# A change to a kernel

A Trainium2 kernel in raw Bass. Each change is traced through the code before it is run; then its result is given, and at the end why.

## The inputs

The reference program's inputs, by name, type and shape:

~~~text
x: float32 [8, 2048, 64]
adj: int32 [2048, 2048]
L0_gnn_W_w: float32 [64, 64]
L0_gnn_W_b: float32 [64]
L0_gnn_a: float32 [128, 2048]
L1_gnn_Wh: float32 [4, 64, 64]
L1_gnn_bh: float32 [4, 64]
L1_gnn_Wo: float32 [64, 256]
L1_gnn_bo: float32 [64]
L1_gnn_gamma: float32 [64]
L1_gnn_beta: float32 [64]
~~~

## The kernel

This version passes the check below. Parts that the changes do not touch are left out, as marked.

~~~python
from contextlib import ExitStack, contextmanager
import concourse.bass as bass
from concourse import mybir
ALU = mybir.AluOpType
ACT = mybir.ActivationFunctionType
AX = mybir.AxisListType
F32 = mybir.dt.float32
F16 = mybir.dt.float16
BF16 = mybir.dt.bfloat16
I32 = mybir.dt.int32
U32 = mybir.dt.uint32
P = 128
B, N, D = 8, 2048, 64
H = 4
NT = N // P
BD = B * D
BANK = 512
SCALE = 32768.0
MASKED_SCORE = 1e16
EPS = 1e-5
LAYER1 = B * H
INSTANCES = LAYER1 + B
OPERAND_DMAS = 6
G = 4
UNITS = B * NT // G
FINISH_STEPS = 42
FLUSH = 5
HALF = NT // 2 * D
def build(nc, x, adj, w0, b0, a, wh, bh, wo, bo, gamma, beta, out):
    ctx = ExitStack()
    with ctx:
        def sb(name, shape, dt):
            return ctx.enter_context(nc.sbuf_tensor(name, shape, dt))
        def dram(name, shape, dt):
            return nc.dram_tensor(name, shape, dt, kind="Internal").ap()
        made = {}
        def sem(name):
            if name not in made:
                made[name] = ctx.enter_context(nc.semaphore(name))
            return made[name]
# ... lines 41 to 46 left out
        ident = sb("ident", [P, P], F32)
        ident16 = sb("ident16", [P, P], BF16)
# ... lines 49 to 58 left out
        q_head = operands[:, 0]
        q_tail = operands[:, 1]
        k_both = operands[:, 2]
        v_parts = sb("v_parts", [P, 2, NT * P], F16)
        scores = sb("scores", [P, 2, N], F32)
        probs = sb("probs", [P, 2, N], F32)
        probsT = sb("probsT", [P, 2, 2, 4, BANK], F16)
        probsT_hi, probsT_lo = probsT[:, 0], probsT[:, 1]
        mask_slot = sb("mask_slot", [P, 2, N], BF16)
        outs = sb("outs", [P, 2, NT * D], F32)
# ... lines 69 to 71 left out
        neg_max = sb("neg_max", [P, 2], F32)
# ... lines 73 to 81 left out
        h32 = mask_slot[:, :, :].rearrange("p u n -> p (u n)").bitcast(F32)
        aT = probsT[:, 1].rearrange("p a k n -> p (a k n)").bitcast(F32).rearrange("p (t f) -> p t f", t=NT)
        a_work = (work, h32.rearrange("p (k n) -> p k n", k=4))
        w_nat = scratch[:, 0:7 * D]
        small = sb("small", [P, 4, NT], F32)
        stats = sb("stats", [P, 3, NT // 2], F32)
        turned = probsT[:, :, :, :, :].rearrange("p a b k n -> p a (b k n)")
        full = turned[:, :, 0:3 * 2 * BANK].bitcast(F32).rearrange("p u (k n) -> p u k n", k=3)
        lead = turned[:, :, 0:3 * 2 * BANK].bitcast(BF16).rearrange("p u (k n w) -> p u k n w", k=3, w=2)[:, :, :, :, 1]
        last_hi = turned[:, :, 3 * 2 * BANK:3 * 2 * BANK + BANK]
        rest = mask_slot[:, :, :].bitcast(F16).rearrange("p u (k n) -> p u k n", k=4)
        ps = ctx.enter_context(nc.psum_tensor("ps", [P, 8, BANK], F32))
        block = ctx.enter_context(nc.Block())
        def pair(ap):
            return ap.rearrange("p (b c) -> p b c", c=D)
        def attention(first, last, eng, step, peeled=2):
            def apart(instance, parity, tiles, fresh):
                for t in tiles:
                    def tile(lag, t=t):
                        if t >= lag:
                            return parity, t - lag
                        return None if fresh else (1 - parity, NT + t - lag)
                    step((instance - LAYER1) * NT + t, t % 2, instance, t, parity, tile)
            def head(instance, parity, fresh=False):
                apart(instance, parity, range(2), fresh)
            def body(instance, parity, fresh=False):
                apart(instance, parity, range(2, peeled), fresh)
                with strided(eng, peeled, NT, 2) as t:
                    for u in range(2):
                        step((instance - LAYER1) * NT + t + u, u, instance, t + u, parity, lambda lag: (parity, t + u - lag))
# ... lines 112 to 121 left out
        def unrolled(eng, step):
            def run(i, p, fresh=False):
                for t in range(NT):
                    def back(lag, t=t):
                        if t >= lag:
                            return i, p, t - lag
                        return None if fresh else (i - 1, 1 - p, NT + t - lag)
                    step(i * NT + t, i, t, p, back)
            run(0, 0, True)
            with eng.Fori(0, LAYER1 // 2 - 1) as r:
                run(r * 2 + 1, 1)
                run(r * 2 + 2, 0)
            run(LAYER1 - 1, 1)
            for t in range(NT, NT + FLUSH):
                step((LAYER1 - 1) * NT + t, LAYER1, t, 0, lambda lag: (LAYER1 - 1, 1, t - lag) if t - lag < NT else None)
        @contextmanager
        def strided(eng, first, end, by):
            with eng.Fori(first // by, end // by) as i:
                yield i * by
        def col(ap, i, w=1):
            return ap[:, i * w:(i + 1) * w] if isinstance(i, int) else ap[:, bass.ts(i, w)]
        def gate(eng, name):
            eng.sem_inc(sem(f"{name}_gate"), 1)
        def since(eng, s, n):
            if not (isinstance(n, int) and n <= 0):
                eng.wait_ge(s, n)
        def stage16(buffer, u, at, n):
            return buffer[:, u, at // 2:(at + n) // 2].bitcast(F16)
        def x_parts(u):
            return stage16(scores, u, 0, G * P).rearrange("p (s k c) -> p s k c", s=G, k=2)
        def xT_parts(u):
            return stage16(scores, u, G * P, G * P)
        def z_in(u):
            return stage16(scores, u, 0, H * G * P)
        def zT_parts(u):
            return stage16(scores, u, H * G * P // 2 * 2, H * G * P)
        def h_parts(u):
            return stage16(probs, u, 0, H * G * P)
        def hT_parts(u):
            return stage16(probs, u, H * G * P, H * G * P)
        def banks16(bank, n):
            return ps[:, bank:bank + n, :].rearrange("p a n -> p (a n)").bitcast(F16)
        def outs_free(eng, instance):
            since(eng, sem("outs_taken"), instance - 1)
        def units(eng, step):
            step(0, 0)
            step(1, 1)
            with strided(eng, 2, UNITS - 2, 2) as k:
                for u in range(2):
                    step(k + u, u)
            step(UNITS - 2, 0)
            step(UNITS - 1, 1)
        def within(k):
            return not isinstance(k, int) or 0 <= k < UNITS
        ones16 = k_both[:, 1, 0:P]
        TURN_BANK = (4, 5, 6, 5)
        BANK_OF = ((4, 5, 6, 4), (6, 5, 4, 6))
        MIDDLE = (5, 4)
        PLACE = ((0, 1, 2), (0, 2, 1))
        def out_slot(tt):
            return ps[:, 7, tt % 8 * D:(tt % 8 + 1) * D]
        def value_sum(u):
            return scores[:, u, N // 2:N]
        def value_parts(u):
            return outs[:, u, :].bitcast(F16)
        def products(u):
            return ps[:, 2 + 2 * u:4 + 2 * u, :].rearrange("p a n -> p (a n)").rearrange("p (s h d) -> p s h d", s=G, h=H)
        def by_tiles(parts, part):
            return parts.rearrange("p (h s k d) -> p s h k d", h=H, s=G, k=2)[:, :, :, part, :]
        def tile_part(u, part):
            return h_parts(u)[:, 0:G * P].rearrange("p (s k d) -> p s k d", s=G, k=2)[:, :, part, :]
        def stores(k, u):
            return (k - u) * 8
        def half_x1(c):
            return col(xs, c, HALF)
        def half_out(b, half):
            return out[b].rearrange("(p t) c -> p (t c)", t=NT)[:, half * HALF:(half + 1) * HALF]
        def finish(eng, c, u, half, name):
            last = name == "last"
            n = 1 if last else c + 1
# ... lines 202 to 205 left out
            def grid(ap):
                return ap.rearrange("p (t c) -> p t c", c=D)
            def over_features(ap):
                return ap.rearrange("p (t o) -> p t o", o=1).to_broadcast([P, NT // 2, D])
            def row(k):
                return rows[:, k:k + 1, :].to_broadcast([P, NT // 2, D])
            steps = []
            def then(instruction):
                steps.append(1)
                instruction.then_inc(sem(f"{name}_step"), 1)
                eng.wait_ge(sem(f"{name}_step"), len(steps) if last else c * FINISH_STEPS + len(steps))
                gate(eng, name)
            def signal(what, instruction, n):
                instruction.then_inc(sem(f"{name}_{what}"), 1)
                eng.wait_ge(sem(f"{name}_{what}"), n)
                gate(eng, name)
            def total(v, k):
                if last:
                    then(eng.tensor_reduce(stats[:, k, :], grid(v), AX.X, ALU.add))
                    return
                w, v, s = D // 2, grid(v), grid(squares)
                while w:
                    o = s[:, :, 0:w] if w > 1 else stats[:, k, :].rearrange("p (t o) -> p t o", o=1)
                    then(eng.tensor_tensor(o, v[:, :, 0:w], v[:, :, w:2 * w], ALU.add))
                    v, w = s, w // 2
# ... lines 231 to 258 left out
        def _(sp):
# ... lines 260 to 271 left out
            def load_adj(t, u):
                sp.dma_start(adj_slot[:, u, :],
                             adj.rearrange("(p t) m -> p (t m)", t=NT)[:, bass.ts(t, N)]).then_inc(sem(f"adj_loaded{u}"), 16)
# ... lines 275 to 300 left out
            def load_part(i, parity, k):
                s = sem(f"operands{parity}")
                if k == 5:
                    sp.dma_start(v_parts[:, parity, :], h_d[:, i, :] if isinstance(i, int) else h_d[:, bass.ds(i, 1), :]).then_inc(s, 16)
                    return
                to, half, part, rows_ = ((q_head, 0, 0, D), (q_tail, 0, 1, D), (k_both, 0, 0, P), (q_head, 1, 0, D), (q_tail, 1, 1, D))[k]
                at = i * P + part * D
                sp.dma_start(to[half * D:half * D + rows_, parity, :],
                             hT_d[at:at + rows_, :] if isinstance(i, int) else hT_d[bass.ds(at, rows_), :]).then_inc(s, 16)
            for i in range(2):
                for k in range(OPERAND_DMAS):
                    load_part(i, i, k)
            def step(g, u, instance, t, parity, tile):
                if t is None:
                    return
                if not (isinstance(g, int) and g == 0):
                    sp.wait_ge(sem("l2_masked1"), g)
                    gate(sp, "sp")
                sp.dma_start(mask_slot[:, 1 - u, :], col(mask, (t + 1) % NT, N)).then_inc(sem(f"mask_staged{1 - u}"), 16)
                k = t - 2 if isinstance(t, int) else OPERAND_DMAS
                if 0 <= k < OPERAND_DMAS and more(instance):
# ... lines 322 to 325 left out
            def more(instance):
                return not isinstance(instance, int) or instance not in (0, LAYER1 - 1, LAYER1, INSTANCES - 1)
            def store_z(i):
                sp.wait_ge(sem("outs_taken"), i + 1)
                gate(sp, "sp")
                sp.dma_start(z_d[:, i, :] if isinstance(i, int) else z_d[:, bass.ds(i, 1), :], z_parts).then_inc(sem("z_stored"), 16)
            def layer1_step(g, i, t, p, back):
                if t == 3 and not isinstance(i, int):
                    sp.wait_ge(sem("weighed"), i * NT)
                    gate(sp, "sp")
                    for k in range(OPERAND_DMAS):
                        load_part(i + 1, 1 - p, k)
                if t == 5 and not (isinstance(i, int) and i == 0):
                    store_z(i - 1)
            unrolled(sp, layer1_step)
            store_z(LAYER1 - 1)
            sp.wait_ge(sem("z_stored"), 16 * LAYER1)
            def load_z(b, j):
                sp.dma_start(z_in(j % 2).rearrange("p (h n) -> p h n", h=H),
                             z_d[:, b * H:(b + 1) * H, j * G * P:(j + 1) * G * P] if isinstance(b, int) else
                             z_d[:, bass.ts(b, H), j * G * P:(j + 1) * G * P]).then_inc(sem(f"z_in{j % 2}"), 16)
# ... lines 347 to 369 left out
            for i in range(2):
                for k in range(OPERAND_DMAS):
                    load_part(LAYER1 + i, i, k)
            sp.dma_start(mask_slot[:, 0, :], mask[:, 0:N]).then_inc(sem("mask_staged0"), 16)
            attention(LAYER1, INSTANCES, sp, step, 2 + OPERAND_DMAS)
            sp.wait_ge(sem("mask_staged0"), 16 * (B * NT // 2 + 1))
# ... lines 376 to 379 left out
        def _(pool):
# ... lines 381 to 390 left out
            pool.tensor_copy(ident16[:, :], ident[:, :]).then_inc(sem("pool_const"), 1)
            pool.tensor_copy(ident_h[:, :], ident[:, :]).then_inc(sem("pool_const"), 1)
            pool.wait_ge(sem("x_loaded"), 16 * B)
            with strided(pool, 0, NT, 2) as t:
# ... lines 395 to 405 left out
            def part_step(k, u):
                since(pool, sem("p1_xT"), k - 1)
                gate(pool, "pool")
                x1 = col(xs, k, G * D).rearrange("p (s c) -> p s c", s=G)
                pool.tensor_copy(x_parts(u)[:, :, 0, :], x1).then_inc(sem("x1_hi"), 1)
                pool.wait_ge(sem("x1_hi"), k + 1)
                gate(pool, "pool")
                pool.tensor_tensor(x_parts(u)[:, :, 1, :], x1, x_parts(u)[:, :, 0, :], ALU.subtract).then_inc(sem("x1_lo"), 1)
            def value_step(k, u):
                pool.wait_ge(sem("p1_value"), k + 1)
                gate(pool, "pool")
                since(pool, sem(f"h_stored{u}"), stores(k, u))
                gate(pool, "pool")
                v = value_sum(u).rearrange("p (s h d) -> p s h d", s=G, h=H)
                pool.tensor_copy(by_tiles(value_parts(u), 0), v).then_inc(sem("p1_value_hi"), 1)
                pool.wait_ge(sem("p1_value_hi"), k + 1)
                gate(pool, "pool")
                pool.tensor_tensor(by_tiles(value_parts(u), 1), v, by_tiles(value_parts(u), 0), ALU.subtract).then_inc(sem("p1_value_lo"), 1)
            def p1_step(k, u):
                part_step(k, u)
                if within(k - 2):
                    value_step(k - 2, u)
            units(pool, p1_step)
            value_step(UNITS - 2, 0)
            value_step(UNITS - 1, 1)
            def remainder(q, place, u, g, source):
                pool.wait_ge(sem(source), g - 1)
                gate(pool, "pool")
                if q == 0:
                    since(pool, sem("weighed"), g - 3)
                    gate(pool, "pool")
                pool.tensor_tensor(rest[:, u, q, :], full[:, u, place, :], lead[:, u, place, :], ALU.subtract).then_inc(sem(f"part_lo{q}"), 1)
            def split_z(i, p, k):
                n = i * 4 + k + 1
                z = outs[:, p, k * 4 * D:(k + 1) * 4 * D].rearrange("p (t d) -> p t d", t=4)
                parts = z_parts.rearrange("p (t k d) -> p t k d", t=NT, k=2)[:, k * 4:(k + 1) * 4]
                inverses = row_inv[:, p, k * 4:(k + 1) * 4].rearrange("p (t o) -> p t o", o=1).to_broadcast([P, 4, D])
                pool.wait_ge(sem("z_leaky"), n)
                gate(pool, "pool")
                pool.wait_ge(sem("inverse"), n)
                gate(pool, "pool")
                pool.tensor_tensor(z, z, inverses, ALU.mult).then_inc(sem("z_scaled"), 1)
                pool.wait_ge(sem("z_scaled"), n)
                gate(pool, "pool")
                if k == 0:
                    since(pool, sem("z_stored"), i * 16)
                    gate(pool, "pool")
                pool.tensor_copy(parts[:, :, 0, :], z).then_inc(sem("z_hi"), 1)
                pool.wait_ge(sem("z_hi"), n)
                gate(pool, "pool")
                pool.tensor_tensor(parts[:, :, 1, :], z, parts[:, :, 0, :], ALU.subtract).then_inc(sem("outs_taken" if k == 3 else "z_lo"), 1)
            def layer1_step(g, i, t, p, back):
                u = t % 2
                if back(2):
                    remainder(0, 0, u, g, "first_copied")
                    remainder(1, PLACE[u][1], u, g, "mid_copied")
                    remainder(2, PLACE[u][2], u, g, "mid_copied")
                if back(5) and back(5)[2] % 4 == 3:
                    split_z(back(5)[0], back(5)[1], back(5)[2] // 4)
            unrolled(pool, layer1_step)
            def half_batch(b, u, half):
                c = 2 * b + half
                pool.wait_ge(sem("l2_out_copied"), b * NT + (half + 1) * (NT // 2))
                pool.wait_ge(sem("l2_inverse"), b * NT + (half + 1) * (NT // 2))
                gate(pool, "pool")
                finish(pool, c, u, half, "f")
                pool.dma_start(half_out(b, half), half_x1(c)).then_inc(sem("out_stored"), 16)
            pool.wait_ge(sem("z_stored"), 16 * LAYER1)
            with strided(pool, 0, B - 2, 2) as b:
# ... lines 475 to 485 left out
        def _(pe):
# ... lines 487 to 525 left out
                    def products(t, hi, lo, start, stop):
                        for j in range(4):
                            m = mask[:, bass.ds(t * N + (sweep + u) * (4 * P) + j * P, P)]
                            pe.matmul(ps[:, 4 * u + j, :], m, hi, start=start, stop=False)
                            last = pe.matmul(ps[:, 4 * u + j, :], m, lo, start=False, stop=stop)
                        return last
# ... lines 532 to 538 left out
            def turn_x1(k, u):
                since(pe, sem("x1_lo"), k + 1)
                since(pe, sem("p1_xT_copied"), k - 1)
                for s in range(G):
                    last = pe.transpose(banks16(u, 1)[:, s * P:(s + 1) * P],
                                        x_parts(u).rearrange("p s k c -> p s (k c)")[:, s, :], ident_h[:, :])
                last.then_inc(sem("p1_xT"), 1)
            def turn_h(k, u):
                pe.wait_ge(sem("p1_lo"), k + 1)
                since(pe, sem("p1_hT_a"), k)
                since(pe, sem("p1_hT_b"), k)
                for c in range(H * G):
                    last = pe.transpose(banks16(6, 2)[:, c * P:(c + 1) * P], h_parts(u)[:, c * P:(c + 1) * P], ident_h[:, :])
                last.then_inc(sem("p1_hT"), 1)
            def p1_step(k, u):
                pe.wait_ge(sem("p1_xT_copied"), k + 1)
                since(pe, sem("p1_lo"), k - 1)
                for s in range(G):
                    o = ps[:, 2 + 2 * u + s // 2, (s % 2) * H * D:(s % 2 + 1) * H * D]
                    for part in range(2):
                        last = pe.matmul(o, xT_parts(u)[:, s * P:(s + 1) * P], w16[:, 0, part, :], start=(part == 0), stop=(part == 1))
                last.then_inc(sem("p1_h"), 1)
                if within(k + 1):
                    turn_x1(k + 1, 1 - u)
                if within(k - 1):
                    turn_h(k - 1, 1 - u)
# ... lines 565 to 569 left out
                def half(c):
                    since(pe, sem(f"l2_masked{c}"), g)
                    for q in range(2):
                        o = ps[:, 2 * c + q, :]
                        w = slice((2 * c + q) * BANK, (2 * c + q + 1) * BANK)
                        k = col(k_both[:, parity], t, P)
                        pe.matmul(o, k, q_head[:, parity, w], start=True, stop=False)
                        last = pe.matmul(o, k, q_tail[:, parity, w], start=False, stop=True)
                    last.then_inc(sem(f"l2_scores{c}"), 1)
                new, old = tile(1), tile(2)
                def turn(q, slot):
                    for j in range(4):
                        c = 4 * q + j
                        last = pe.matmul(ps[:, TURN_BANK[q], j * P:(j + 1) * P], probs[:, slot, c * P:(c + 1) * P], ident[:, :],
                                         start=(j == 0), stop=(j == 3), is_transpose=True, skip_group_check=True)
                    last.then_inc(sem(f"l2_turned{q}"), 1)
                def weigh(q, lag):
                    pe.wait_ge(sem(f"l2_part_lo{q}"), g - lag + 1)
                    slot, held = (u - lag) % 2, tile(lag)[0]
                    for j in range(4):
                        c = 4 * q + j
                        w, v, v_tail = slice(j * P, (j + 1) * P), slice(c * P, c * P + D), slice(c * P + D, (c + 1) * P)
                        hi, lo = probsT_hi[:, slot, q, w], probsT_lo[:, slot, q, w]
                        pe.matmul(ps[:, 7, 0:D], hi, v_parts[:, held, v], start=(c == 0), stop=False)
                        pe.matmul(ps[:, 7, 0:D], hi, v_parts[:, held, v_tail], start=False, stop=False)
                        last = pe.matmul(ps[:, 7, 0:D], lo, v_parts[:, held, v], start=False, stop=(c == NT - 1))
                    return last
# ... lines 597 to 621 left out
            def layer1_step(g, i, t, p, back):
                u = t % 2
                live = t < NT
                turning = back(2)
                if live and t == 0:
                    pe.wait_ge(sem(f"operands{p}"), (i - p) * (8 * OPERAND_DMAS) + 16 * OPERAND_DMAS)
                for c in range(2):
                    if live:
                        since(pe, sem(f"masked{c}"), g)
                        for b in (2 * c, 2 * c + 1):
                            w = slice(b * BANK, (b + 1) * BANK)
                            for rows_ in (q_head, q_tail):
                                scored = pe.matmul(ps[:, b, :], k_both[:, p, t * P:(t + 1) * P], rows_[:, p, w],
                                                   start=(rows_ is q_head), stop=(rows_ is q_tail))
                        scored.then_inc(sem(f"scores{c}"), 1)
                    for b in (2 * c, 2 * c + 1):
                        if not turning:
                            continue
                        if b == 0:
                            pe.wait_ge(sem("exp_done"), g - 1)
                            since(pe, sem("mid_copied"), g - 2)
                        if b == 2:
                            since(pe, sem("part_lo3"), g - 2)
                        if b == 3:
                            pe.wait_ge(sem("first_copied"), g - 1)
                        for j in range(4):
                            key = (4 * b + j) * P
                            flipped = pe.matmul(ps[:, BANK_OF[u][b], j * P:(j + 1) * P], probs[:, u, key:key + P], ident[:, :],
                                                start=(j == 0), stop=(j == 3), is_transpose=True, skip_group_check=True)
                        flipped.then_inc(sem(f"turned{b}"), 1)
                if back(3):
                    old, held, tt = back(3)
                    if tt % 4 == 0:
                        since(pe, sem("out_copied"), old * 4 + tt // 4)
                    for q in range(4):
                        pe.wait_ge(sem(f"part_lo{q}"), g - 2)
                        for j in range(4):
                            w, c = slice(j * P, (j + 1) * P), 4 * q + j
                            v, v_tail = slice(c * P, c * P + D), slice(c * P + D, (c + 1) * P)
                            hi = last_hi[:, 1 - u, w] if q == 3 else lead[:, 1 - u, PLACE[1 - u][q], w]
                            pe.matmul(out_slot(tt), hi, v_parts[:, held, v], start=(c == 0), stop=False)
                            pe.matmul(out_slot(tt), hi, v_parts[:, held, v_tail], start=False, stop=False)
                            added = pe.matmul(out_slot(tt), rest[:, 1 - u, q, w], v_parts[:, held, v], start=False, stop=(c == NT - 1))
                    added.then_inc(sem("weighed"), 1)
            unrolled(pe, layer1_step)
            def turn_z(k, u):
                pe.wait_ge(sem(f"z_in{u}"), (k - u) * 8 + 16)
                since(pe, sem("p2_zT_a"), k - 1)
                since(pe, sem("p2_zT_b"), k - 1)
                for c in range(H * G):
                    last = pe.transpose(banks16(2 * u, 2)[:, c * P:(c + 1) * P], z_in(u)[:, c * P:(c + 1) * P], ident_h[:, :])
                last.then_inc(sem("p2_zT"), 1)
            def turn_h2(k, u):
                pe.wait_ge(sem("p2_lo"), k + 1)
                since(pe, sem("p2_hT"), k - 1)
                for s in range(G):
                    last = pe.transpose(banks16(6 + u, 1)[:, s * P:(s + 1) * P], h_parts(u)[:, s * P:(s + 1) * P], ident_h[:, :])
                last.then_inc(sem("p2_turned"), 1)
# ... lines 680 to 699 left out
        def _(act):
            act.wait_ge(sem("a_turned"), 4)
            for q in range(4):
                act.copy(aT[:, 4 * q:4 * q + 4, :], ps[:, 2 + q, :].rearrange("p (j n) -> p j n", j=4)).then_inc(sem("a_copied"), 1)
            with strided(act, 0, NT, 2) as t:
                for u in range(2):
# ... lines 706 to 717 left out
            def copy_xT(k, u):
                act.wait_ge(sem("p1_xT"), k + 1)
                since(act, sem("p1_h"), k - 1)
                act.copy(xT_parts(u), banks16(u, 1)[:, 0:G * P]).then_inc(sem("p1_xT_copied"), 1)
            def copy_hT(k, u):
                act.wait_ge(sem("p1_hT"), k + 1)
                since(act, sem(f"hT_stored{u}"), stores(k, u))
                act.copy(hT_parts(u)[:, 0:2 * G * P], banks16(6, 1)).then_inc(sem("p1_hT_a"), 1)
            def p1_step(k, u):
                act.wait_ge(sem("p1_h"), k + 1)
                since(act, sem("p1_hT"), k - 1)
                since(act, sem(f"h_stored{u}"), stores(k, u))
                act.copy(by_tiles(h_parts(u), 0), products(u)).then_inc(sem("p1_hi"), 1)
                if within(k + 1):
                    copy_xT(k + 1, 1 - u)
                if within(k - 1):
                    copy_hT(k - 1, 1 - u)
# ... lines 735 to 737 left out
            def step(g, u, instance, t, parity, tile):
                if isinstance(t, int) and t == 2:
                    outs_free(act, instance)
                if tile(1):
# ... lines 742 to 744 left out
                    act.activation(probs[:, 1 - u, :], scores[:, 1 - u, :], ACT.Exp, bias=neg_max[:, 1 - u:2 - u], scale=-1.0,
                                   accum_out=col(row_sum[:, old], tt)).then_inc(sem("l2_exp_done"), 1)
                def head(q, slot, n):
                    act.wait_ge(sem(f"l2_turned{q}"), n)
                    act.activation(probsT_hi[:, slot, q, :], ps[:, TURN_BANK[q], :], ACT.Copy, scale=SCALE).then_inc(sem(f"l2_part_hi{q}"), 1)
                if tile(2):
                    head(3, u, g - 1)
                if tile(1):
                    head(0, 1 - u, g)
                if tile(3):
                    old, tt = tile(3)
                    act.wait_ge(sem("l2_weighed"), g - 2)
                    act.activation(col(outs[:, old], tt, D), ps[:, 7, 0:D], ACT.Copy, scale=1.0 / SCALE).then_inc(sem("l2_out_copied"), 1)
                if tile(1):
                    head(1, 1 - u, g)
                    head(2, 1 - u, g)
            def layer1_step(g, i, t, p, back):
                u = t % 2
                if back(1):
                    old, held, tt = back(1)
                    act.wait_ge(sem("masked1"), g)
                    since(act, sem("turned3"), g - 2)
                    act.activation(probs[:, 1 - u, :], scores[:, 1 - u, :], ACT.Exp, bias=neg_max[:, 1 - u:2 - u], scale=-1.0,
                                   accum_out=row_sum[:, held, tt:tt + 1]).then_inc(sem("exp_done"), 1)
                if back(4) and back(4)[2] % 4 == 3:
                    old, held, tt = back(4)
                    k = tt // 4
                    act.wait_ge(sem("weighed"), g - 3)
                    act.activation(outs[:, held, k * 4 * D:(k + 1) * 4 * D], ps[:, 7, k % 2 * 4 * D:(k % 2 + 1) * 4 * D], ACT.Copy,
                                   scale=1.0 / SCALE).then_inc(sem("out_copied"), 1)
                if back(2):
                    since(act, sem("weighed"), g - 3)
                    act.wait_ge(sem("turned2"), g - 1)
                    act.activation(full[:, u, 1:3, :], ps[:, MIDDLE[u]:MIDDLE[u] + 2, :], ACT.Copy, scale=SCALE).then_inc(sem("mid_copied"), 1)
                    act.wait_ge(sem("turned3"), g - 1)
                    act.activation(last_hi[:, u, :], ps[:, BANK_OF[u][3], :], ACT.Copy, scale=SCALE).then_inc(sem("part_hi3"), 1)
            unrolled(act, layer1_step)
            def copy_zT(k, u):
                act.wait_ge(sem("p2_zT"), k + 1)
                since(act, sem("p2_h"), k - 1)
                act.copy(zT_parts(u)[:, 0:2 * G * P], banks16(2 * u, 1)).then_inc(sem("p2_zT_a"), 1)
            def p2_step(k, u):
                act.wait_ge(sem("p2_h"), k + 1)
                since(act, sem("p2_turned"), k - 1)
                since(act, sem(f"h2_stored{u}"), stores(k, u))
                act.copy(tile_part(u, 0), ps[:, 4 + u, 0:G * D].rearrange("p (s d) -> p s d", s=G)).then_inc(sem("p2_hi"), 1)
                if within(k + 1):
                    copy_zT(k + 1, 1 - u)
                if within(k - 1):
                    copy_h2T(k - 1, 1 - u)
            def copy_h2T(k, u):
                act.wait_ge(sem("p2_turned"), k + 1)
                since(act, sem(f"h2T_stored{u}"), stores(k, u))
                act.copy(hT_parts(u)[:, 0:G * P], banks16(6 + u, 1)[:, 0:G * P]).then_inc(sem("p2_hT"), 1)
            copy_zT(0, 0)
            units(act, p2_step)
# ... lines 801 to 803 left out
        def _(dve):
# ... lines 805 to 839 left out
            def over(ap):
                return ap.rearrange("p (b o) -> p b o", o=1).to_broadcast([P, B, D])
# ... lines 842 to 890 left out
            def copy_hT(k, u):
                dve.wait_ge(sem("p1_hT"), k + 1)
                since(dve, sem(f"hT_stored{u}"), stores(k, u))
                dve.tensor_copy(hT_parts(u)[:, 2 * G * P:4 * G * P], banks16(7, 1)).then_inc(sem("p1_hT_b"), 1)
            def p1_step(k, u):
                dve.wait_ge(sem("p1_hi"), k + 1)
                since(dve, sem("p1_value_lo"), k - 1)
                dve.tensor_tensor(value_sum(u).rearrange("p (s h d) -> p s h d", s=G, h=H), products(u),
                                  bh_rows[:, :, :].rearrange("p (o h) d -> p o h d", o=1).to_broadcast([P, G, H, D]),
                                  ALU.add).then_inc(sem("p1_value"), 1)
                dve.tensor_tensor(by_tiles(h_parts(u), 1), products(u), by_tiles(h_parts(u), 0), ALU.subtract).then_inc(sem("p1_lo"), 1)
                if within(k - 1):
                    copy_hT(k - 1, 1 - u)
            units(dve, p1_step)
            copy_hT(UNITS - 1, 1)
            def step(g, u, instance, t, parity, tile):
                def masked(c):
                    dve.wait_ge(sem(f"l2_scores{c}"), g + 1)
                    if c == 1:
# ... lines 910 to 916 left out
                    dve.tensor_tensor_reduce(scores[:, u, w], ps[:, 2 * c:2 * c + 2, :].rearrange("p a n -> p (a n)"), mask_slot[:, u, w],
                                             -1.0, start, ALU.add, ALU.min,
                                             (neg_max0 if c == 0 else neg_max)[:, u:u + 1]).then_inc(sem(f"l2_masked{c}"), 1)
                def remainder(q, slot, n):
                    dve.wait_ge(sem(f"l2_part_hi{q}"), n)
                    dve.scalar_tensor_tensor(probsT_lo[:, slot, q, :], ps[:, TURN_BANK[q], :], SCALE, probsT_hi[:, slot, q, :],
                                             ALU.mult, ALU.subtract).then_inc(sem(f"l2_part_lo{q}"), 1)
                if t is not None:
                    masked(0)
# ... lines 926 to 934 left out
                if tile(1):
                    new, tt = tile(1)
                    dve.wait_ge(sem("l2_exp_done"), g)
                    dve.reciprocal(col(row_inv[:, new], tt), col(row_sum[:, new], tt)).then_inc(sem("l2_inverse"), 1)
            def layer1_step(g, i, t, p, back):
                u = t % 2
                if back(2):
                    dve.wait_ge(sem("turned0"), g - 1)
                    since(dve, sem("weighed"), g - 3)
                    dve.tensor_scalar(full[:, u, 0, :], ps[:, BANK_OF[u][0], :], SCALE, None, ALU.mult).then_inc(sem("first_copied"), 1)
                for c in range(2):
                    if t < NT:
                        dve.wait_ge(sem(f"scores{c}"), g + 1)
                        if c == 0:
                            since(dve, sem("exp_done"), g - 1)
                        else:
                            dve.wait_ge(sem("masked0"), g + 1)
                        gate(dve, "dve")
                        w = slice(c * 2 * BANK, (c + 1) * 2 * BANK)
                        start = 3.0e38 if c == 0 else neg_max0[:, u:u + 1]
                        dve.tensor_tensor_reduce(scores[:, u, w], ps[:, 2 * c:2 * c + 2, :].rearrange("p a n -> p (a n)"),
                                                 mask[:, t * N + c * 2 * BANK:t * N + (c + 1) * 2 * BANK], -1.0, start, ALU.add, ALU.min,
                                                 (neg_max0 if c == 0 else neg_max)[:, u:u + 1]).then_inc(sem(f"masked{c}"), 1)
                if back(5) and back(5)[2] % 4 == 3:
                    old, held, tt = back(5)
                    k = tt // 4
                    dve.wait_ge(sem("out_copied"), old * 4 + k + 1)
                    four = outs[:, held, k * 4 * D:(k + 1) * 4 * D]
                    dve.scalar_tensor_tensor(four, four, 0.2, four, ALU.mult, ALU.max).then_inc(sem("z_leaky"), 1)
                if back(2):
                    dve.wait_ge(sem("part_hi3"), g - 1)
                    dve.scalar_tensor_tensor(rest[:, u, 3, :], ps[:, BANK_OF[u][3], :], SCALE, last_hi[:, u, :],
                                             ALU.mult, ALU.subtract).then_inc(sem("part_lo3"), 1)
                    old, held, tt = back(2)
                    if tt % 4 == 3:
                        dve.wait_ge(sem("exp_done"), g - 1)
                        dve.reciprocal(row_inv[:, held, tt - 3:tt + 1], row_sum[:, held, tt - 3:tt + 1]).then_inc(sem("inverse"), 1)
            dve.wait_ge(sem("mask_ready"), NT)
            unrolled(dve, layer1_step)
            def copy_zT(k, u):
                dve.wait_ge(sem("p2_zT"), k + 1)
                since(dve, sem("p2_h"), k - 1)
                dve.tensor_copy(zT_parts(u)[:, 2 * G * P:4 * G * P], banks16(2 * u + 1, 1)).then_inc(sem("p2_zT_b"), 1)
            def p2_step(k, u):
                dve.wait_ge(sem("p2_hi"), k + 1)
                dve.tensor_tensor(tile_part(u, 1), ps[:, 4 + u, 0:G * D].rearrange("p (s d) -> p s d", s=G), tile_part(u, 0),
                                  ALU.subtract).then_inc(sem("p2_lo"), 1)
                if within(k + 1):
                    copy_zT(k + 1, 1 - u)
# ... lines 984 to 990 left out
_INS = ['x', 'adj', 'L0_gnn_W_w', 'L0_gnn_W_b', 'L0_gnn_a', 'L1_gnn_Wh', 'L1_gnn_bh', 'L1_gnn_Wo', 'L1_gnn_bo',
        'L1_gnn_gamma', 'L1_gnn_beta']
def kernel(**inputs):
# ... lines 994 to 999 left out
    for name in _INS:
        v = _np.ascontiguousarray(inputs[name])
        arrays[f"in_{name}"] = v
        args.append(nc.dram_tensor(f"in_{name}", v.shape, _mybir.dt.from_np(v.dtype), kind="ExternalInput").ap())
    args.append(nc.dram_tensor("out_0", (B, N, D), F32, kind="ExternalOutput").ap())
# ... lines 1005 to 1008 left out
~~~

## The check

Each version is built for the chip and then run in the instruction-level simulator with its race detector on. The run must end, and the outputs must be finite and agree with the reference within bounds. A version can fail by a data race, a semaphore race, a deadlock, NaN or inf, wrong values, a read of memory that it has not written, or a refusal by the build. The simulator fills memory that was never written with NaN and refuses most reads of bytes that still belong to an earlier tile. The race detector takes semaphore waits and drains, with what follows from them, as order. Queue order serves between TensorE's matmuls and transposes, except in the row-tile case below; on another engine it does not order a compute instruction's write after an earlier compute instruction's read, whatever the distance. It also counts as data races, when nothing orders them, two engines on one PSUM bank and 32-partition quadrant, reads included; two matmuls from different row tiles of one tiling mode into one bank and quadrant; and two Pool instructions in which different Q7 cores both read or both write the same 16 partitions, the cores being counted from each operand's start partition. A wait on an engine's compute instruction covers its earlier compute instructions. Most reads of SBUF or PSUM bytes last written under another tensor's name are refused, padding included.

## Change 1, to the kernel above

~~~diff
--- before.py
+++ after.py
@@ -25,6 +25,8 @@
 UNITS = B * NT // G
 FINISH_STEPS = 42
 FLUSH = 5
+LOG_SCALE = 10.397207708399179
+OWN = 3 * BANK
 HALF = NT // 2 * D
 def build(nc, x, adj, w0, b0, a, wh, bh, wo, bo, gamma, beta, out):
     ctx = ExitStack()
@@ -85,11 +87,11 @@
         w_nat = scratch[:, 0:7 * D]
         small = sb("small", [P, 4, NT], F32)
         stats = sb("stats", [P, 3, NT // 2], F32)
-        turned = probsT[:, :, :, :, :].rearrange("p a b k n -> p a (b k n)")
-        full = turned[:, :, 0:3 * 2 * BANK].bitcast(F32).rearrange("p u (k n) -> p u k n", k=3)
-        lead = turned[:, :, 0:3 * 2 * BANK].bitcast(BF16).rearrange("p u (k n w) -> p u k n w", k=3, w=2)[:, :, :, :, 1]
-        last_hi = turned[:, :, 3 * 2 * BANK:3 * 2 * BANK + BANK]
-        rest = mask_slot[:, :, :].bitcast(F16).rearrange("p u (k n) -> p u k n", k=4)
+        high = probs[:, :, :].rearrange("p u n -> p (u n)").bitcast(BF16).rearrange("p (u n w) -> p u n w", u=2, w=2)[:, :, :, 1]
+        highT = probsT[:, 0].rearrange("p u k n -> p u (k n)").bitcast(BF16)
+        lowT = probsT[:, 1].rearrange("p u k n -> p u (k n)")
+        low = mask_slot[:, :, :].bitcast(F16)
+        shifted_max = sb("shifted_max", [P, 2], F32)
         ps = ctx.enter_context(nc.psum_tensor("ps", [P, 8, BANK], F32))
         block = ctx.enter_context(nc.Block())
         def pair(ap):
@@ -175,11 +177,12 @@
             return not isinstance(k, int) or 0 <= k < UNITS
         ones16 = k_both[:, 1, 0:P]
         TURN_BANK = (4, 5, 6, 5)
-        BANK_OF = ((4, 5, 6, 4), (6, 5, 4, 6))
-        MIDDLE = (5, 4)
-        PLACE = ((0, 1, 2), (0, 2, 1))
+        def high_bank(half):
+            return ps[:, 4 + half, :].bitcast(BF16)
+        def turns(g, u):
+            return (g - u) * 8 + 16
         def out_slot(tt):
-            return ps[:, 7, tt % 8 * D:(tt % 8 + 1) * D]
+            return ps[:, 6 + tt // 4 % 2, tt % 4 * D:(tt % 4 + 1) * D]
         def value_sum(u):
             return scores[:, u, N // 2:N]
         def value_parts(u):
@@ -337,6 +340,14 @@
                         load_part(i + 1, 1 - p, k)
                 if t == 5 and not (isinstance(i, int) and i == 0):
                     store_z(i - 1)
+                if back(2):
+                    sp.wait_ge(sem("low_head"), g - 1)
+                    gate(sp, "sp")
+                    sp.wait_ge(sem("low_rest"), g - 1)
+                    gate(sp, "sp")
+                    since(sp, sem("weighed"), g - 3)
+                    gate(sp, "sp")
+                    sp.dma_start_transpose(lowT[:, t % 2, :].rearrange("p (c q) -> p c q", q=P), low[:, t % 2, :]).then_inc(sem(f"low_turned{t % 2}"), 16)
             unrolled(sp, layer1_step)
             store_z(LAYER1 - 1)
             sp.wait_ge(sem("z_stored"), 16 * LAYER1)
@@ -428,13 +439,6 @@
             units(pool, p1_step)
             value_step(UNITS - 2, 0)
             value_step(UNITS - 1, 1)
-            def remainder(q, place, u, g, source):
-                pool.wait_ge(sem(source), g - 1)
-                gate(pool, "pool")
-                if q == 0:
-                    since(pool, sem("weighed"), g - 3)
-                    gate(pool, "pool")
-                pool.tensor_tensor(rest[:, u, q, :], full[:, u, place, :], lead[:, u, place, :], ALU.subtract).then_inc(sem(f"part_lo{q}"), 1)
             def split_z(i, p, k):
                 n = i * 4 + k + 1
                 z = outs[:, p, k * 4 * D:(k + 1) * 4 * D].rearrange("p (t d) -> p t d", t=4)
@@ -455,11 +459,14 @@
                 gate(pool, "pool")
                 pool.tensor_tensor(parts[:, :, 1, :], z, parts[:, :, 0, :], ALU.subtract).then_inc(sem("outs_taken" if k == 3 else "z_lo"), 1)
             def layer1_step(g, i, t, p, back):
-                u = t % 2
-                if back(2):
-                    remainder(0, 0, u, g, "first_copied")
-                    remainder(1, PLACE[u][1], u, g, "mid_copied")
-                    remainder(2, PLACE[u][2], u, g, "mid_copied")
+                u = 1 - t % 2
+                if back(1):
+                    pool.wait_ge(sem("exp_done"), g)
+                    gate(pool, "pool")
+                    if back(3):
+                        pool.wait_ge(sem(f"low_turned{u}"), turns(g - 3, u))
+                        gate(pool, "pool")
+                    pool.tensor_tensor(low[:, u, N - OWN:N], probs[:, u, N - OWN:N], high[:, u, N - OWN:N], ALU.subtract).then_inc(sem("low_rest"), 1)
                 if back(5) and back(5)[2] % 4 == 3:
                     split_z(back(5)[0], back(5)[1], back(5)[2] // 4)
             unrolled(pool, layer1_step)
@@ -625,44 +632,40 @@
                 turning = back(2)
                 if live and t == 0:
                     pe.wait_ge(sem(f"operands{p}"), (i - p) * (8 * OPERAND_DMAS) + 16 * OPERAND_DMAS)
-                for c in range(2):
+                if back(4):
+                    old, held, tt = back(4)
+                    pe.wait_ge(sem(f"low_turned{u}"), turns(g - 4, u))
+                    for c in range(NT):
+                        added = pe.matmul(out_slot(tt), lowT[:, u, c * P:(c + 1) * P], v_parts[:, held, c * P:c * P + D],
+                                          start=False, stop=(c == NT - 1))
+                    added.then_inc(sem("weighed"), 1)
+                for half in range(2):
                     if live:
-                        since(pe, sem(f"masked{c}"), g)
-                        for b in (2 * c, 2 * c + 1):
+                        since(pe, sem(f"masked{half}"), g)
+                        for b in (2 * half, 2 * half + 1):
                             w = slice(b * BANK, (b + 1) * BANK)
-                            for rows_ in (q_head, q_tail):
-                                scored = pe.matmul(ps[:, b, :], k_both[:, p, t * P:(t + 1) * P], rows_[:, p, w],
-                                                   start=(rows_ is q_head), stop=(rows_ is q_tail))
-                        scored.then_inc(sem(f"scores{c}"), 1)
-                    for b in (2 * c, 2 * c + 1):
-                        if not turning:
-                            continue
-                        if b == 0:
+                            pe.matmul(ps[:, b, :], k_both[:, p, t * P:(t + 1) * P], q_head[:, p, w], start=True, stop=False)
+                            scored = pe.matmul(ps[:, b, :], k_both[:, p, t * P:(t + 1) * P], q_tail[:, p, w], start=False, stop=True)
+                        scored.then_inc(sem(f"scores{half}"), 1)
+                    if turning:
+                        if half == 0:
                             pe.wait_ge(sem("exp_done"), g - 1)
-                            since(pe, sem("mid_copied"), g - 2)
-                        if b == 2:
-                            since(pe, sem("part_lo3"), g - 2)
-                        if b == 3:
-                            pe.wait_ge(sem("first_copied"), g - 1)
-                        for j in range(4):
-                            key = (4 * b + j) * P
-                            flipped = pe.matmul(ps[:, BANK_OF[u][b], j * P:(j + 1) * P], probs[:, u, key:key + P], ident[:, :],
-                                                start=(j == 0), stop=(j == 3), is_transpose=True, skip_group_check=True)
-                        flipped.then_inc(sem(f"turned{b}"), 1)
+                        since(pe, sem(f"high_copied{half}"), g - 2)
+                        for j in range(8):
+                            key = (8 * half + j) * P
+                            flipped = pe.transpose(high_bank(half)[:, j * P:(j + 1) * P], high[:, u, key:key + P], ident16[:, :])
+                        flipped.then_inc(sem(f"turned{half}"), 1)
                 if back(3):
                     old, held, tt = back(3)
                     if tt % 4 == 0:
-                        since(pe, sem("out_copied"), old * 4 + tt // 4)
-                    for q in range(4):
-                        pe.wait_ge(sem(f"part_lo{q}"), g - 2)
-                        for j in range(4):
-                            w, c = slice(j * P, (j + 1) * P), 4 * q + j
-                            v, v_tail = slice(c * P, c * P + D), slice(c * P + D, (c + 1) * P)
-                            hi = last_hi[:, 1 - u, w] if q == 3 else lead[:, 1 - u, PLACE[1 - u][q], w]
-                            pe.matmul(out_slot(tt), hi, v_parts[:, held, v], start=(c == 0), stop=False)
-                            pe.matmul(out_slot(tt), hi, v_parts[:, held, v_tail], start=False, stop=False)
-                            added = pe.matmul(out_slot(tt), rest[:, 1 - u, q, w], v_parts[:, held, v], start=False, stop=(c == NT - 1))
-                    added.then_inc(sem("weighed"), 1)
+                        since(pe, sem("out_copied"), old * 4 + tt // 4 - 1)
+                    for c in range(NT):
+                        if c % 8 == 0:
+                            pe.wait_ge(sem(f"high_copied{c // 8}"), g - 2)
+                        w = highT[:, 1 - u, c * P:(c + 1) * P]
+                        pe.matmul(out_slot(tt), w, v_parts[:, held, c * P:c * P + D], start=(c == 0), stop=False)
+                        added = pe.matmul(out_slot(tt), w, v_parts[:, held, c * P + D:(c + 1) * P], start=False, stop=False)
+                    added.then_inc(sem("high_weighed"), 1)
             unrolled(pe, layer1_step)
             def turn_z(k, u):
                 pe.wait_ge(sem(f"z_in{u}"), (k - u) * 8 + 16)
@@ -762,22 +765,21 @@
                 u = t % 2
                 if back(1):
                     old, held, tt = back(1)
-                    act.wait_ge(sem("masked1"), g)
-                    since(act, sem("turned3"), g - 2)
-                    act.activation(probs[:, 1 - u, :], scores[:, 1 - u, :], ACT.Exp, bias=neg_max[:, 1 - u:2 - u], scale=-1.0,
+                    act.wait_ge(sem("max_shifted"), g)
+                    since(act, sem("turned1"), g - 2)
+                    since(act, sem("low_rest"), g - 2)
+                    since(act, sem("low_head"), g - 2)
+                    act.activation(probs[:, 1 - u, :], scores[:, 1 - u, :], ACT.Exp, bias=shifted_max[:, 1 - u:2 - u], scale=-1.0,
                                    accum_out=row_sum[:, held, tt:tt + 1]).then_inc(sem("exp_done"), 1)
                 if back(4) and back(4)[2] % 4 == 3:
                     old, held, tt = back(4)
                     k = tt // 4
                     act.wait_ge(sem("weighed"), g - 3)
-                    act.activation(outs[:, held, k * 4 * D:(k + 1) * 4 * D], ps[:, 7, k % 2 * 4 * D:(k % 2 + 1) * 4 * D], ACT.Copy,
-                                   scale=1.0 / SCALE).then_inc(sem("out_copied"), 1)
+                    act.copy(outs[:, held, k * 4 * D:(k + 1) * 4 * D], ps[:, 6 + k % 2, 0:4 * D]).then_inc(sem("out_copied"), 1)
                 if back(2):
-                    since(act, sem("weighed"), g - 3)
-                    act.wait_ge(sem("turned2"), g - 1)
-                    act.activation(full[:, u, 1:3, :], ps[:, MIDDLE[u]:MIDDLE[u] + 2, :], ACT.Copy, scale=SCALE).then_inc(sem("mid_copied"), 1)
-                    act.wait_ge(sem("turned3"), g - 1)
-                    act.activation(last_hi[:, u, :], ps[:, BANK_OF[u][3], :], ACT.Copy, scale=SCALE).then_inc(sem("part_hi3"), 1)
+                    since(act, sem("high_weighed"), g - 3)
+                    act.wait_ge(sem("turned1"), g - 1)
+                    act.copy(highT[:, u, N // 2:N], high_bank(1)).then_inc(sem("high_copied1"), 1)
             unrolled(act, layer1_step)
             def copy_zT(k, u):
                 act.wait_ge(sem("p2_zT"), k + 1)
@@ -940,8 +942,8 @@
                 u = t % 2
                 if back(2):
                     dve.wait_ge(sem("turned0"), g - 1)
-                    since(dve, sem("weighed"), g - 3)
-                    dve.tensor_scalar(full[:, u, 0, :], ps[:, BANK_OF[u][0], :], SCALE, None, ALU.mult).then_inc(sem("first_copied"), 1)
+                    since(dve, sem("high_weighed"), g - 3)
+                    dve.tensor_copy(highT[:, u, 0:N // 2], high_bank(0)).then_inc(sem("high_copied0"), 1)
                 for c in range(2):
                     if t < NT:
                         dve.wait_ge(sem(f"scores{c}"), g + 1)
@@ -961,13 +963,18 @@
                     dve.wait_ge(sem("out_copied"), old * 4 + k + 1)
                     four = outs[:, held, k * 4 * D:(k + 1) * 4 * D]
                     dve.scalar_tensor_tensor(four, four, 0.2, four, ALU.mult, ALU.max).then_inc(sem("z_leaky"), 1)
+                if t < NT:
+                    dve.wait_ge(sem("masked1"), g + 1)
+                    dve.tensor_scalar(shifted_max[:, u:u + 1], neg_max[:, u:u + 1], LOG_SCALE, None, ALU.add).then_inc(sem("max_shifted"), 1)
+                if back(1):
+                    dve.wait_ge(sem("exp_done"), g)
+                    if back(3):
+                        dve.wait_ge(sem(f"low_turned{1 - u}"), turns(g - 3, 1 - u))
+                    dve.tensor_tensor(low[:, 1 - u, 0:N - OWN], probs[:, 1 - u, 0:N - OWN], high[:, 1 - u, 0:N - OWN],
+                                      ALU.subtract).then_inc(sem("low_head"), 1)
                 if back(2):
-                    dve.wait_ge(sem("part_hi3"), g - 1)
-                    dve.scalar_tensor_tensor(rest[:, u, 3, :], ps[:, BANK_OF[u][3], :], SCALE, last_hi[:, u, :],
-                                             ALU.mult, ALU.subtract).then_inc(sem("part_lo3"), 1)
                     old, held, tt = back(2)
                     if tt % 4 == 3:
-                        dve.wait_ge(sem("exp_done"), g - 1)
                         dve.reciprocal(row_inv[:, held, tt - 3:tt + 1], row_sum[:, held, tt - 3:tt + 1]).then_inc(sem("inverse"), 1)
             dve.wait_ge(sem("mask_ready"), NT)
             unrolled(dve, layer1_step)
~~~

### Trace

1. The diff in order, without judgement.
- Constants: `LOG_SCALE`, and `OWN` = 1536.
- Views: `high` (upper 16-bit words of `probs`), `highT` (`probsT[:, 0]`), `lowT` (`probsT[:, 1]`), `low` (`mask_slot` as F16). New tensor `shifted_max`.
- `high_bank` = banks 4 and 5; `out_slot` alternates banks 6 and 7; `turns` counts DMA completions.
- SP: one `dma_start_transpose` per tile, semaphores `low_turned0/1`.
- Pool: three remainders replaced by one subtraction over columns 512..2047, `low_rest`.
- PE: low products at lag 4, bf16 transposes, high products at lag 3, `high_weighed`.
- ACT: Exp bias, its waits, `outs` copy, second half of `highT`.
- DVE: first half of `highT`, `shifted_max`, `low` columns 0..511; the `exp_done` wait before the reciprocal is gone.

2. Is the arithmetic the same? ln 32768 = 15 × 0.693147 = 10.39721, so Exp now gives 32768·p. `row_sum` gains the same factor, the `outs` copy drops `1.0 / SCALE`, and the reciprocal cancels it. The leaky step is homogeneous for a positive factor. `high` is `probs` truncated to bf16; the rest is below about 32768/128 = 256, inside F16. The dropped low×tail product is some 2^-18 relative. Values agree.

3. Views and operands. `probs` has 2·2048 fp32, hence 8192 halfwords, split `(u n w)` with w=1 the high half; `lead` used the same index. `highT` is [P,2,2048] bf16, `lowT` likewise F16. `high_bank(half)` has 1024 bf16, exactly eight 128-column transposes in 2 KiB. A transpose writes its input dtype: bf16 in, `ident16` bf16, bf16 bank. Each run is even and aligned, as the Trainium skill's PSUM page requires for 2-byte transposes. Pool touches SBUF only. The DMA transpose is issued from SP, 2-byte, 128 partitions, destination SBUF, matching the DMA page's constraints. Output [p, 16, 128] from [128, 2048] fits blocks c of 128 columns: `lowT[p, c, q]` = `low[q, c*128+p]`, which is what the matmul slice expects.

4. Can the transpose read `low` too early, or overwrite `lowT`? At SP step g the tile is g-2. Waits are `low_head` and `low_rest` ≥ g-1, which includes tile g-2. At g=2 this is 1; at g=18, 17; at flush t=17 g=513, 512, and 512 tiles exist. The previous user of `lowT[:, u]` is tile g-4, count g-3, and `since(sp, sem("weighed"), g - 3)` covers it.

5. Can `low` be rewritten under the transpose? At step g Pool and DVE write slot of tile g-1, last used by g-3. `turns(g-3, u)` at g=3, u=0 is 16; at g=4, u=1 is (1-1)*8+16=16; at g=5, u=0 is 32. Both wait. Their ranges 0..511 and 512..2047 do not meet. Two transposes sharing `low_turned0` cannot be in flight together: tile T+2's `low` is written only after T's 16. PE's wait for T is also safe, as T+2 is issued only after T's `weighed`. All transposes are one SP stream, so the crossbar warning does not apply.

6. `probs` slot reuse. Exp for tile g-1 overwrites tile g-3. Its readers are PE (`turned1` ≥ g-2, covering the earlier `turned0` transposes), Pool (`low_rest` ≥ g-2) and DVE (`low_head` ≥ g-2). All three are waited for.

7. Does `shifted_max` or `neg_max` race? The add waits `masked1` ≥ g+1. Before DVE overwrites slot u it waits `exp_done` ≥ g-1, so Exp of tile g-2 has read `shifted_max`. That Exp itself waited `max_shifted` ≥ g-1, so the DVE read of `neg_max` had completed too. The write-after-read on DVE is therefore ordered by semaphores, without relying on the queue.

8. Accumulation in PSUM. High products for T come at the end of step T+3 with start at c=0; low products for T come at the start of step T+4 with `start=False`, before the high start of T+1. Each start clears the bank's bits, but only finished slots are then affected. For tile 0: high at step 3, low at step 4, then tile 1 starts. T's bits are still set when its low part adds.

9. Bank conflicts. Group k of four goes to bank 6+k%2. ACT reads it at step 4k+7 after `weighed` g-3 = 4k+4, while PE is filling the other bank. PE returns at group k+2, with `out_copied` ≥ old*4+tt//4-1; for group 2 that is 1. Banks 4 and 5: PE writes tile g-2 after `high_copied` ≥ g-2, which is tile g-3. Closed.

10. `highT` slot u: both copiers wait `high_weighed` ≥ g-3, tile g-4; PE reads after `high_copied{0,1}` ≥ g-2, tile g-3.

11. The removed `exp_done` wait. The reciprocal needs ≥ g-1. Normally `back(1)` has just waited ≥ g. At flush t=17 `back(1)` is None, yet step 16 waited `exp_done` ≥ 512 = g-1. Covered.

12. Is there a cycle? PE step g starts on the transpose from SP step g-2. Its scores need masked tiles of DVE step g-1. DVE step g needs `turned0` from half 0 of PE step g, then the scores. ACT Exp needs DVE step g-1; its `highT` copy needs half 1 of PE step g. DVE's `low_head` needs ACT's Exp at the start of step g, not its later copy. SP at t=3 waits `weighed` ≥ i*16, the first block of PE step 3, fed by SP step 1. SP at t=5 waits `outs_taken` from Pool step 4, via ACT step 3 and DVE step 4; none needs SP step 5. Every edge points backwards or to an earlier part of the same step. In the flush the last low product is at t=19, split at t=20, within `FLUSH` = 5.

13. Phase edges. Operands of instance i-1 are reloaded after `weighed` i*16, which follows its last high and low products. Later loads into `mask_slot` follow `z_stored`, thus the last `weighed` and the last transpose. Early uses of `mask_slot` and `probsT` are partly in left-out lines; the first writes here follow `exp_done` ≥ 1, behind all five streams' setup as far as printed. `outs` reuse follows Pool's later `low_rest` through SP's transpose and PE.

14. No fault was found in any traced place. The riskiest new access is the SP transpose between rewritten `low` and `lowT`; it is closed by `low_head`, `low_rest`, `weighed` and by the `turns(g-3, ...)` waits. Residual risk lies in the builder's treatment of the 3-D transpose output and in left-out setup lines. The forecast is a pass.

Verdict before the run: it passes the check (chance of passing: 80 in 100).

### Result

The version passed the check. It also gave the right result on a Trainium2 chip.

## Why change 1 passed

A near version failed with a semaphore race:

~~~text
SemaphoreRace: Pool (I-1462) waits for semaphore $122 low_turned >= 16, which can be met by SP (I-195) (incremented it to 16) and also by SP (I-201) (incremented it to 32): on hardware the wait may pass after either.
~~~

From that version to this one:

~~~diff
--- before.py
+++ after.py
@@ -180,4 +180,6 @@
         def high_bank(half):
             return ps[:, 4 + half, :].bitcast(BF16)
+        def turns(g, u):
+            return (g - u) * 8 + 16
         def out_slot(tt):
             return ps[:, 6 + tt // 4 % 2, tt % 4 * D:(tt % 4 + 1) * D]
@@ -346,5 +348,5 @@
                     since(sp, sem("weighed"), g - 3)
                     gate(sp, "sp")
-                    sp.dma_start_transpose(lowT[:, t % 2, :].rearrange("p (c q) -> p c q", q=P), low[:, t % 2, :]).then_inc(sem("low_turned"), 16)
+                    sp.dma_start_transpose(lowT[:, t % 2, :].rearrange("p (c q) -> p c q", q=P), low[:, t % 2, :]).then_inc(sem(f"low_turned{t % 2}"), 16)
             unrolled(sp, layer1_step)
             store_z(LAYER1 - 1)
@@ -462,6 +464,7 @@
                     pool.wait_ge(sem("exp_done"), g)
                     gate(pool, "pool")
-                    since(pool, sem("low_turned"), (g - 2) * 16)
-                    gate(pool, "pool")
+                    if back(3):
+                        pool.wait_ge(sem(f"low_turned{u}"), turns(g - 3, u))
+                        gate(pool, "pool")
                     pool.tensor_tensor(low[:, u, N - OWN:N], probs[:, u, N - OWN:N], high[:, u, N - OWN:N], ALU.subtract).then_inc(sem("low_rest"), 1)
                 if back(5) and back(5)[2] % 4 == 3:
@@ -632,5 +635,5 @@
                 if back(4):
                     old, held, tt = back(4)
-                    pe.wait_ge(sem("low_turned"), (g - 3) * 16)
+                    pe.wait_ge(sem(f"low_turned{u}"), turns(g - 4, u))
                     for c in range(NT):
                         added = pe.matmul(out_slot(tt), lowT[:, u, c * P:(c + 1) * P], v_parts[:, held, c * P:c * P + D],
@@ -966,5 +969,6 @@
                 if back(1):
                     dve.wait_ge(sem("exp_done"), g)
-                    since(dve, sem("low_turned"), (g - 2) * 16)
+                    if back(3):
+                        dve.wait_ge(sem(f"low_turned{1 - u}"), turns(g - 3, 1 - u))
                     dve.tensor_tensor(low[:, 1 - u, 0:N - OWN], probs[:, 1 - u, 0:N - OWN], high[:, 1 - u, 0:N - OWN],
                                       ALU.subtract).then_inc(sem("low_head"), 1)
~~~

The easiest place to break is the reuse of `low` and `lowT` around an asynchronous transpose. Pool and DVE overwrite `low` for tile g-1 only after tile g-3's transpose. PE reads `lowT` only after its own tile's transpose.

In the near version all transposes incremented `low_turned`. Pool's first wait, at g=3, is `(g - 2) * 16` = 16. Tile 0's transpose is issued at SP step 2 and tile 1's at step 3. The second needs `low_head` and `low_rest` ≥ 2, and the `weighed` wait begins only at g=4. So both can be in flight, and the wait for 16 can be met by either, as the message says; I-195 and I-201 are likely these two.

The deciding rule is in the message and in the Trainium skill's DMA page: DMAs in flight together need separate semaphores when a wait counts one and not the other, since their partial increments mix.

Now `low_turned{t % 2}` separates neighbours. Transpose T+2 on the same semaphore needs `low_head` and `low_rest` of tile T+2, and both writers first wait `turns(g - 3, ...)`, which is tile T's full count. Its `weighed` wait also follows PE's wait for T. The counts are 16 for tiles 0 and 1, and 32 for tile 2.

The trace in hindsight. The forecast was right. Step 5 decided it: it shows that two transposes sharing `low_turned0` are never in flight together, and that PE's wait for T precedes the issue of T+2. Its values 16, 16 and 32 recount correctly. Step 4 supplies the `weighed` order that step 5 uses.

Step 13 rested partly on left-out lines ("as far as printed"), and step 5's single transposing stream assumes that left-out lines add no other. The result settles step 14's doubt about the builder and the 3-D transpose output, and the chip run gave the right result too.

To carry over. When a DMA per tile is added to a double-buffered loop, check whether tile T+1's DMA can be issued before tile T's completes. If it can, and a wait counts tile T's DMA but not tile T+1's, give each slot its own semaphore, and check that the next DMA on that semaphore follows every wait for the previous count, or the increments that make up that count.
